# A change to a kernel

A Trainium2 kernel in raw Bass. Each change is traced through the code before it is run; then its result is given, and at the end why.

## The inputs

From the reference program:

~~~python
kernel_name = 'mk_dlrm_tower_d1_rec_r8_456d15'
~~~

The reference program's inputs, by name, type and shape:

~~~text
dense_ctx: float32 [2048, 16]
ids: int32 [2048, 39]
tbl_0: float32 [1000, 16]
tbl_1: float32 [1000, 16]
tbl_2: float32 [12500, 16]
tbl_3: float32 [1000, 16]
tbl_4: float32 [12500, 16]
tbl_5: float32 [1250, 16]
tbl_6: float32 [1000, 16]
tbl_7: float32 [12500, 16]
tbl_8: float32 [1000, 16]
tbl_9: float32 [125000, 16]
tbl_10: float32 [125000, 16]
tbl_11: float32 [12500, 16]
tbl_12: float32 [12500, 16]
tbl_13: float32 [125000, 16]
tbl_14: float32 [125000, 16]
tbl_15: float32 [125000, 16]
tbl_16: float32 [1250, 16]
tbl_17: float32 [1000, 16]
tbl_18: float32 [12500, 16]
tbl_19: float32 [12500, 16]
tbl_20: float32 [1000, 16]
tbl_21: float32 [1250, 16]
tbl_22: float32 [125000, 16]
tbl_23: float32 [1250, 16]
tbl_24: float32 [1250, 16]
tbl_25: float32 [12500, 16]
tbl_26: float32 [1000, 16]
tbl_27: float32 [125000, 16]
tbl_28: float32 [125000, 16]
tbl_29: float32 [1000, 16]
tbl_30: float32 [125000, 16]
tbl_31: float32 [125000, 16]
tbl_32: float32 [1250, 16]
tbl_33: float32 [1250, 16]
tbl_34: float32 [1000, 16]
tbl_35: float32 [125000, 16]
tbl_36: float32 [1000, 16]
tbl_37: float32 [125000, 16]
tbl_38: float32 [1000, 16]
W_top1: float32 [208, 512]
b_top1: float32 [512]
W_top2: float32 [512, 256]
b_top2: float32 [256]
W_top3: float32 [256, 1]
L0_rec_W0: float32 [128, 1521]
L0_rec_b0: float32 [128]
L0_rec_W1: float32 [128, 2496]
L0_rec_b1: float32 [128]
~~~

## The kernel

This version passes the check below. Lines that stand in the diff are not repeated here, as marked.

~~~python
# ... lines 1 to 8 stand in the diff
AX_X = mybir.AxisListType.X
P = 128
B, F, D = 2048, 39, 16
H1, OUT = 64, 128
TILES = B // P
HALVES = 2
DH = D // HALVES
COLS = P * DH
BANK = 512
NBANK = COLS // BANK
# ... lines 19 to 42 stand in the diff
        def ps(name, shape):
            return ctx.enter_context(nc.psum_tensor(name, shape, F32))
        def sem(name):
            return ctx.enter_context(nc.semaphore(name))
# ... lines 47 to 87 stand in the diff
        x_staged = sem("x_staged")
        x_written = [sem(f"x_written{h}") for h in range(HALVES)]
        x_loaded = [sem(f"x_loaded{j}") for j in range(NX)]
# ... lines 91 to 102 stand in the diff
        h2_ready = sem("h2_ready")
# ... lines 104 to 111 stand in the diff
            rows = x_dram[i, h]
            return bass.AP(rows.tensor, rows.offset + base * COLS, [[COLS, F], [step * COLS, GROUPS], [1, COLS]])
        def s_view(i, h, k):
            rows = x_dram[i, h]
            return bass.AP(rows.tensor, rows.offset + k * COLS, [[0, UY], [RX * COLS, VX], [1, COLS]])
        def t_view(i, h, j):
            rows = y_dram[i, h]
# ... lines 119 to 127 stand in the diff
            def write_x(i):
# ... lines 129 to 143 stand in the diff
                sp.dma_start(y_dram[i, h], l0_out[0:H1, h, :]).then_inc(y_written[h], 16)
            def load_t(i, h):
                sp.wait_ge(y_written[h], 16 * (i + 1))
                for j in range(RY):
                    sp.dma_start(t_tiles[:, h, j, :], t_view(i, h, j)).then_inc(t_loaded[h][j], 16)
# ... lines 149 to 189 stand in the diff
                pool.wait_ge(x_transposed, i * HALVES)
                gather(i)
        @block.tensor
        def _(pe):
            emb_v = emb[:].rearrange("p (f d) -> p f d", d=D)
            def transpose_x(i):
                pe.wait_ge(gathered, (i + 1) * (16 * F))
                pe.sem_inc(transpose_begun, 1)
                for h in range(HALVES):
                    for d in range(DH):
# ... lines 200 to 243 stand in the diff
                    for kt, feat in enumerate((feat_a, feat_b)):
                        last = nc.tensor.matmul(head_banks[m], wt1_sb[:, kt, m * P:(m + 1) * P], feat[:, cols],
                                                start=(kt == 0), stop=(kt == 1))
                    last.then_inc(h1_summed, 1)
            def head2(q):
                pe.wait_ge(h1_ready, M1 * (q + 1))
                for m in range(M2):
                    if q > 0:
                        pe.wait_ge(h2_ready, M2 * (q - 1) + m + 1)
                    for kt in range(M1):
                        last = nc.tensor.matmul(head_banks[M1 + m], wt2_sb[:, kt, m * P:(m + 1) * P],
                                                h1_sb[:, q % 2, kt, :], start=(kt == 0), stop=(kt == M1 - 1))
# ... lines 256 to 273 stand in the diff
                if 1 <= q <= QB:
                    head2(q - 1)
                if q >= 2:
                    head3(q - 2)
        @block.scalar
        def _(act):
# ... lines 280 to 314 stand in the diff
                for m in range(M1):
                    act.wait_ge(h1_summed, M1 * q + m + 1)
                    nc.scalar.activation(h1_sb[:, q % 2, m, :], head_banks[m], ACT.Relu,
                                         bias=bt1_sb[:, m:m + 1]).then_inc(h1_ready, 1)
            def take2(q):
                if q >= 2:
                    act.wait_ge(y_summed, q - 1)
                for m in range(M2):
                    act.wait_ge(h2_summed, M2 * q + m + 1)
                    nc.scalar.activation(h2_sb[:, q % 2, m, :], head_banks[M1 + m], ACT.Relu,
                                         bias=bt2_sb[:, m:m + 1]).then_inc(h2_ready, 1)
            for q in range(QB + 1):
                if q < QB:
                    take1(q)
                if q >= 1:
# ... lines 330 to 358 stand in the diff
                nc.vector.tensor_reduce(feat_b[H1:P, bass.ds(i * P, P)], rows, AX_X, ALU.add).then_inc(reduced0, 1)
            def reduce1(i):
# ... lines 361 to 385 stand in the diff
                                      head_banks[M1 + M2][0:1, :]).then_inc(y_ready, 1)
def shifts(j, r):
# ... lines 388 to 397 stand in the diff
                    continue
                seen.add((min(h, m), max(h, m)))
                forward[r * GROUPS + g, n] = h * F + m
                if h != m:
                    backward[r * GROUPS + g, n] = m * F + h
# ... lines 403 to 413 stand in the diff
def rows_or_zero(w, place):
    laid = np.zeros(place.shape + (w.shape[0],), w.dtype)
    laid[place >= 0] = w.T[place[place >= 0]]
    return laid
def kernel(**inputs):
    import concourse.bacc as bacc
# ... lines 420 to 436 stand in the diff
        "wt2": a["W_top2"].reshape(M1, P, HID2).transpose(1, 0, 2),
        "bt2": a["b_top2"].reshape(M2, P).T,
        "wt3": a["W_top3"].reshape(M2, P).T,
        "ident": np.eye(P, dtype=np.float32),
    }
    arrays |= {f"tbl_{f}": a[f"tbl_{f}"] for f in range(F)}
    arrays = {f"in_{name}": np.ascontiguousarray(x) for name, x in arrays.items()}
    nc = bacc.Bacc("TRN2", target_bir_lowering=False, num_devices=1)
# ... lines 445 to 451 stand in the diff
    return result.results[0]["out_y"]
~~~

## The check

Each version is built for the chip and then run in the instruction-level simulator with its race detector on. The run must end, and the outputs must be finite and agree with the reference within bounds. A version can fail by a data race, a semaphore race, a deadlock, NaN or inf, wrong values, a read of memory that it has not written, or a refusal by the build. The simulator fills memory that was never written with NaN and refuses most reads of bytes that still belong to an earlier tile.

## Change 1, to the kernel above

~~~diff
--- before.py
+++ after.py
@@ -1,8 +1,10 @@
+from collections import namedtuple
 from contextlib import ExitStack
 import concourse.bass as bass
 import numpy as np
 from concourse import mybir
 F32 = mybir.dt.float32
+F32R = mybir.dt.float32r
 I32 = mybir.dt.int32
 ALU = mybir.AluOpType
 ACT = mybir.ActivationFunctionType
@@ -19,24 +21,40 @@
 GROUPS = 3
 P0 = GROUPS * F
 SHIFT_BASE_STEP = [(0, 0), (35, 5), (4, 22), (0, 5), (28, 0)]
-PAIRS = [(0, 1), (0, 3), (0, 2), (1, 2), (1, 4), (3, 4), (2, 4)]
 NX = len(SHIFT_BASE_STEP)
-N0 = len(PAIRS)
 XROWS = max(b + s * (GROUPS - 1) for b, s in SHIFT_BASE_STEP) + F
 COPIES = [(at, min(F, XROWS - at)) for at in range(0, XROWS, F)]
 RY, RX, UY, VX = 4, 5, 16, 8
-N1 = RY * RX
-NZ = 6
-REDUCE_AT = 10
+STEPS0 = [(None, [(0, 2), (1, 2)]), (None, [(1, 4), (2, 4)]), ([(3, 4)], [(0, 1), (0, 3)])]
+STEPS1 = [([(k, 0), (k, 1)], [(k, 2), (k, 3)]) for k in range(RX)]
+REDUCE_AT = 2
+NPLAIN = NSPLIT = 2
 HID1, HID2 = 512, 256
 M1, M2 = HID1 // P, HID2 // P
 QB = B // BANK
-BASE = N0
-PER_TILE = 2 * (N0 + N1)
-AT_L0_ODD, AT_L1_EVEN, AT_L0_EVEN, AT_L1_ODD = 0, N0, N0 + N1, 2 * N0 + N1
-AT_L1_LAST = N0 + N1
-assert PER_TILE % NZ == 0
-def interaction_kernel(nc, *, dense_t, ids, tables, w0a, w0b, b0, w1, b1, wt1, bt1, wt2, bt2, wt3, ident, out):
+TILES_PER_Q = TILES // QB
+Count = namedtuple("Count", "units plains splits")
+def size(steps):
+    splits = sum(split is not None for split, _ in steps)
+    return Count(len(steps) + splits, len(steps), splits)
+def plus(*counts):
+    return Count(*(sum(column) for column in zip(*counts)))
+C0, C1 = size(STEPS0), size(STEPS1)
+PROLOGUE = Count(0, 0, 0)
+L0_ODD = C0
+L1_EVEN = plus(C0, C0)
+L0_EVEN = L1_LAST = plus(C0, C0, C1)
+L1_ODD = plus(C0, C0, C1, C0)
+PER_TILE = plus(C0, C0, C1, C1)
+assert PER_TILE.plains % NPLAIN == 0 and PER_TILE.splits % NSPLIT == 0
+def before(i, turn):
+    return Count(*(i * per + at for per, at in zip(PER_TILE, turn)))
+def products_of(steps, split):
+    return [pair for step in steps for pair in (step[0] if split else step[1]) or ()]
+PLAIN0, SPLIT0 = products_of(STEPS0, False), products_of(STEPS0, True)
+PLAIN1, SPLIT1 = products_of(STEPS1, False), products_of(STEPS1, True)
+def interaction_kernel(nc, *, dense_t, ids, tables, w0_plain, w0_split, b0, w1_plain, w1_split, b1,
+                       wt1, bt1, wt2, bt2, wt3, ident, out):
     with ExitStack() as ctx:
         def sb(name, shape, dt=F32):
             return ctx.enter_context(nc.sbuf_tensor(name, shape, dt))
@@ -47,41 +65,55 @@
         x_dram = nc.dram_tensor("x_rows", [TILES, HALVES, XROWS, COLS], F32, kind="Internal").ap()
         y_dram = nc.dram_tensor("y_rows", [TILES, HALVES, H1, COLS], F32, kind="Internal").ap()
         ident_sb = sb("ident_sb", [P, P])
-        ids_all = sb("ids_all", [P, TILES * F], I32)
         ids_now = sb("ids_now", [P, F], I32)
         emb = sb("emb", [P, F * D])
-        x_stage = sb("x_stage", [F, HALVES, COLS])
+        x_stage = sb("x_stage", [P, COLS])
         x_tiles = sb("x_tiles", [P0, NX, COLS])
         s_tiles = sb("s_tiles", [P, HALVES, RX, COLS])
         t_tiles = sb("t_tiles", [P, HALVES, RY, COLS])
-        z_ring = sb("z_ring", [P, NZ, COLS])
+        plain_ring = sb("plain_ring", [P, NPLAIN, 2, COLS])
+        split_whole = sb("split_whole", [P, 2, COLS])
+        high_ring = sb("high_ring", [P, NSPLIT, 2, COLS], F32R)
+        low_ring = sb("low_ring", [P, NSPLIT, 2, COLS], F32R)
         l0_out = sb("l0_out", [P, HALVES, COLS])
         l1_out = sb("l1_out", [P, HALVES, COLS])
-        w0_sb = sb("w0_sb", [P0, N0 * OUT])
-        w0b_sb = sb("w0b_sb", [P0, N0 * OUT])
-        w1_sb = sb("w1_sb", [P, N1, OUT])
+        w0_sb = sb("w0_sb", [P0, len(PLAIN0), OUT])
+        w0_high = sb("w0_high", [P0, len(SPLIT0), OUT], F32R)
+        w0_low = sb("w0_low", [P0, len(SPLIT0), OUT], F32R)
+        w1_sb = sb("w1_sb", [P, len(PLAIN1), OUT])
+        w1_high = sb("w1_high", [P, len(SPLIT1), OUT], F32R)
+        w1_low = sb("w1_low", [P, len(SPLIT1), OUT], F32R)
         b0_sb = sb("b0_sb", [P, 1])
         b1_sb = sb("b1_sb", [P, 1])
         feat_a = sb("feat_a", [P, B])
         feat_b = sb("feat_b", [P, B])
-        wt1_sb = sb("wt1_sb", [P, 2, HID1])
-        wt2_sb = sb("wt2_sb", [P, M1, HID2])
         wt3_sb = sb("wt3_sb", [P, M2])
         bt1_sb = sb("bt1_sb", [P, M1])
         bt2_sb = sb("bt2_sb", [P, M2])
-        h1_sb = z_ring[:, 0:4, :].rearrange("p (b m) (q c) -> p b (m q) c", b=2, c=BANK)
-        h2_sb = z_ring[:, 4:6, :].rearrange("p b (m c) -> p b m c", c=BANK)
-        y_sb = sb("y_sb", [1, B])
+        w0_plain_in = plain_ring[0:P0, 0, :, :].rearrange("p a c -> p (a c)")[:, 0:2 * len(PLAIN0) * OUT]
+        w0_plain_in = w0_plain_in.rearrange("p (o n c) -> p o n c", o=2, c=OUT)
+        w0_split_in = plain_ring[0:P0, 1, :, :].rearrange("p a c -> p (a c)")[:, 0:2 * len(SPLIT0) * OUT]
+        w0_split_in = w0_split_in.rearrange("p (o n c) -> p o n c", o=2, c=OUT)
+        w1_split_in = l1_out[:].rearrange("p a c -> p (a c)")[:, 0:len(SPLIT1) * OUT]
+        w1_split_in = w1_split_in.rearrange("p (n c) -> p n c", c=OUT)
+        wt1_sb = s_tiles[:, 0, 0, :].rearrange("p (a c) -> p a c", c=HID1)
+        wt2_sb = s_tiles[:, 0, 1, :].rearrange("p (a c) -> p a c", c=HID2)
+        h1_sb = plain_ring[:].rearrange("p b m (q c) -> p b (m q) c", c=BANK)
+        h2_sb = split_whole[:].rearrange("p b (m c) -> p b m c", c=BANK)
+        y_sb = l1_out[0:1, :, :].rearrange("p a c -> p (a c)")
         ps_x = ps("ps_x", [P, HALVES, COLS])
         ps_0 = ps("ps_0", [P, COLS])
         ps_1 = ps("ps_1", [P, COLS])
+        head_banks = [acc[:, q * BANK:(q + 1) * BANK]
+                      for acc in (ps_x[:, 0, :], ps_x[:, 1, :], ps_0, ps_1) for q in range(2)]
         consts_in = sem("consts_in")
         ids_in = sem("ids_in")
-        ids_copied = sem("ids_copied")
         gathered = sem("gathered")
         gather_begun = sem("gather_begun")
         transpose_begun = sem("transpose_begun")
-        w0_summed = sem("w0_summed")
+        weights_summed = sem("weights_summed")
+        weights_high = sem("weights_high")
+        weights_split = sem("weights_split")
         feat_zeroed = sem("feat_zeroed")
         dense_in = sem("dense_in")
         x_transposed = sem("x_transposed")
@@ -91,12 +123,16 @@
         s_loaded = [[sem(f"s_loaded{h}_{k}") for k in range(RX)] for h in range(HALVES)]
         t_loaded = [[sem(f"t_loaded{h}_{j}") for j in range(RY)] for h in range(HALVES)]
         y_written = [sem(f"y_written{h}") for h in range(HALVES)]
-        products_formed = sem("products_formed")
-        products_used = sem("products_used")
+        units_formed = sem("units_formed")
+        highs_formed = sem("highs_formed")
+        lows_formed = sem("lows_formed")
+        plains_used = sem("plains_used")
+        splits_used = sem("splits_used")
         l0_evacuated = sem("l0_evacuated")
         l1_evacuated = sem("l1_evacuated")
         reduced0 = sem("reduced0")
         reduced1 = sem("reduced1")
+        head_weights_in = sem("head_weights_in")
         h1_summed = sem("h1_summed")
         h1_ready = sem("h1_ready")
         h2_summed = sem("h2_summed")
@@ -104,8 +140,10 @@
         y_summed = sem("y_summed")
         y_ready = sem("y_ready")
         y_out = sem("y_out")
-        CONSTS = 11
-        head_banks = [acc[:, q * BANK:(q + 1) * BANK] for acc in (ps_0, ps_1, ps_x[:, 0, :], ps_x[:, 1, :]) for q in range(2)]
+        consts = ((ident_sb, ident), (w0_plain_in, w0_plain), (w0_split_in, w0_split), (b0_sb, b0),
+                  (w1_split_in, w1_split), (w1_sb, w1_plain), (b1_sb, b1), (wt3_sb, wt3), (bt1_sb, bt1),
+                  (bt2_sb, bt2))
+        CONSTS_LANDED = 16 * len(consts)
         block = ctx.enter_context(nc.Block())
         def x_view(i, h, j):
             base, step = SHIFT_BASE_STEP[j]
@@ -119,9 +157,7 @@
             return bass.AP(rows.tensor, rows.offset + j * COLS, [[RY * COLS, UY], [0, VX], [1, COLS]])
         @block.sync
         def _(sp):
-            sp.dma_start(ids_all[:], ids).then_inc(ids_in, 16)
-            for dst, src in ((ident_sb, ident), (w0_sb, w0a), (w0b_sb, w0b), (b0_sb, b0), (w1_sb, w1), (b1_sb, b1),
-                             (wt1_sb, wt1), (wt2_sb, wt2), (wt3_sb, wt3), (bt1_sb, bt1), (bt2_sb, bt2)):
+            for dst, src in consts:
                 sp.dma_start(dst[:], src).then_inc(consts_in, 16)
             sp.wait_ge(feat_zeroed, 1)
             sp.dma_start(feat_b[0:D, :], dense_t).then_inc(dense_in, 16)
@@ -129,15 +165,16 @@
                 for h in range(HALVES):
                     sp.wait_ge(x_staged, 2 * i + h + 1)
                     for at, count in COPIES:
-                        sp.dma_start(x_dram[i, h, at:at + count], x_stage[0:count, h, :]).then_inc(x_written[h], 16)
+                        sp.dma_start(x_dram[i, h, at:at + count], x_stage[h * 64:h * 64 + count, :])\
+                            .then_inc(x_written[h], 16)
             def load_x(i, h):
                 sp.wait_ge(x_written[h], 16 * len(COPIES) * (i + 1))
-                for j in range(NX):
+                for j in (2, 0, 1, 4, 3):
                     sp.dma_start(x_tiles[:, j, :], x_view(i, h, j)).then_inc(x_loaded[j], 16)
-            def load_s(i, h, free_from=None):
+            def load_s(i, h, turn=None):
                 for k in range(RX):
-                    if free_from is not None:
-                        sp.wait_ge(products_formed, free_from + RY * (k + 1))
+                    if turn is not None:
+                        sp.wait_ge(units_formed, turn.units + 2 * (k + 1))
                     sp.dma_start(s_tiles[:, h, k, :], s_view(i, h, k)).then_inc(s_loaded[h][k], 16)
             def write_y(i, h):
                 sp.wait_ge(l0_evacuated, 2 * i + h + 1)
@@ -149,41 +186,42 @@
             write_x(0)
             load_x(0, 0)
             load_s(0, 0)
-            sp.wait_ge(products_formed, BASE)
+            sp.wait_ge(units_formed, C0.units)
             load_x(0, 1)
-            load_s(0, 1)
             write_y(0, 0)
             load_t(0, 0)
+            load_s(0, 1)
             write_y(0, 1)
             load_t(0, 1)
             with sp.Fori(0, TILES - 1) as i:
-                base = i * PER_TILE + BASE
                 write_x(i + 1)
-                sp.wait_ge(products_formed, base + AT_L1_EVEN)
+                sp.wait_ge(units_formed, before(i, L1_EVEN).units)
                 load_x(i + 1, 0)
-                load_s(i + 1, 0, base + AT_L1_EVEN)
+                load_s(i + 1, 0, before(i, L1_EVEN))
                 write_y(i + 1, 0)
                 load_t(i + 1, 0)
-                sp.wait_ge(products_formed, base + AT_L1_ODD)
+                sp.wait_ge(units_formed, before(i, L1_ODD).units)
                 load_x(i + 1, 1)
-                load_s(i + 1, 1, base + AT_L1_ODD)
+                load_s(i + 1, 1, before(i, L1_ODD))
                 write_y(i + 1, 1)
                 load_t(i + 1, 1)
+            sp.wait_ge(units_formed, before(TILES - 1, L1_LAST).units)
+            sp.dma_start(wt1_sb, wt1).then_inc(head_weights_in, 16)
+            sp.dma_start(wt2_sb, wt2).then_inc(head_weights_in, 16)
             sp.wait_ge(y_ready, QB)
-            sp.dma_start(out.rearrange("b o -> o b"), y_sb[:]).then_inc(y_out, 16)
+            sp.dma_start(out.rearrange("b o -> o b"), y_sb).then_inc(y_out, 16)
             sp.wait_ge(y_out, 16)
         @block.gpsimd
         def _(pool):
             def gather(i):
-                nc.gpsimd.tensor_copy(ids_now[:], ids_all[:, bass.ds(i * F, F)]).then_inc(ids_copied, 1)
-                pool.wait_ge(ids_copied, i + 1)
+                pool.dma_start(ids_now[:], ids[i]).then_inc(ids_in, 16)
+                pool.wait_ge(ids_in, (i + 1) * 16)
                 pool.sem_inc(gather_begun, 1)
                 for f in range(F):
                     nc.gpsimd.indirect_dma_start(
                         out=emb[:, f * D:(f + 1) * D], out_offset=None, in_=tables[f],
                         in_offset=bass.IndirectOffsetOnAxis(ap=ids_now[:, f:f + 1], axis=0),
                     ).then_inc(gathered, 16)
-            pool.wait_ge(ids_in, 16)
             gather(0)
             with pool.Fori(1, TILES) as i:
                 pool.wait_ge(gathered, i * (16 * F))
@@ -200,44 +238,69 @@
                         last = nc.tensor.transpose(ps_x[0:F, h, d * P:(d + 1) * P], emb_v[:, :, h * DH + d],
                                                    ident_sb[:])
                     last.then_inc(x_transposed, 1)
-            def products(acc, weights, rows, start, count, slot):
-                for n in range(count):
-                    pe.wait_ge(products_formed, start + (n + 1))
+            def plain(acc, weights, unit, slot, rows, first, last):
+                for n in range(len(unit)):
                     for q in range(COLS // BANK):
                         cols = slice(q * BANK, (q + 1) * BANK)
-                        last = nc.tensor.matmul(acc[:, cols], weights(n), z_ring[0:rows, (slot + n) % NZ, cols],
-                                                start=(n == 0), stop=(n == count - 1))
-                    last.then_inc(products_used, 1)
-            def layer0(start, slot):
-                products(ps_0, lambda n: w0_sb[:, n * OUT:(n + 1) * OUT], P0, start, N0, slot)
-            def layer1(start, slot):
-                products(ps_1, lambda n: w1_sb[:, n, :], P, start, N1, slot)
-            pe.wait_ge(consts_in, 16 * CONSTS)
+                        mm = nc.tensor.matmul(acc[:, cols], weights[:, n, :], plain_ring[0:rows, slot, n, cols],
+                                              start=(first and n == 0), stop=(last and n == len(unit) - 1))
+                mm.then_inc(plains_used, 1)
+            def split(acc, high, low, unit, slot, rows, last):
+                for n in range(len(unit)):
+                    passes = ((high, high_ring), (low, high_ring), (high, low_ring))
+                    for m, (weights, ring) in enumerate(passes):
+                        for q in range(COLS // BANK):
+                            cols = slice(q * BANK, (q + 1) * BANK)
+                            mm = nc.tensor.matmul(acc[:, cols], weights[:, n, :], ring[0:rows, slot, n, cols],
+                                                  start=False, stop=(last and n == len(unit) - 1 and m == 2))
+                mm.then_inc(splits_used, 1)
+            def layer(acc, steps, rows, whole, high, low, done, turn):
+                at = at_split = plains = splits = units = 0
+                for step, (split_unit, plain_unit) in enumerate(steps):
+                    end = step == len(steps) - 1
+                    units += 1 if split_unit is None else 2
+                    pe.wait_ge(units_formed, done.units + units)
+                    plain(acc, whole[:, at:at + len(plain_unit), :], plain_unit, (turn.plains + plains) % NPLAIN,
+                          rows, step == 0, end and split_unit is None)
+                    at += len(plain_unit)
+                    plains += 1
+                    if split_unit is not None:
+                        pe.wait_ge(lows_formed, done.splits + (splits + 1))
+                        cut = slice(at_split, at_split + len(split_unit))
+                        split(acc, high[:, cut, :], low[:, cut, :], split_unit, (turn.splits + splits) % NSPLIT,
+                              rows, end)
+                        at_split += len(split_unit)
+                        splits += 1
+            def layer0(i, turn):
+                layer(ps_0, STEPS0, P0, w0_sb, w0_high, w0_low, before(i, turn), turn)
+            def layer1(i, turn):
+                layer(ps_1, STEPS1, P, w1_sb, w1_high, w1_low, before(i, turn), turn)
+            pe.wait_ge(consts_in, CONSTS_LANDED)
             transpose_x(0)
-            pe.wait_ge(w0_summed, 1)
-            layer0(0, 0)
+            pe.wait_ge(weights_split, 2)
+            layer0(0, PROLOGUE)
             with pe.Fori(0, TILES - 1) as i:
-                base = i * PER_TILE + BASE
+                pe.wait_ge(l0_evacuated, i * HALVES + 1)
+                layer0(i, L0_ODD)
                 pe.wait_ge(x_staged, (i + 1) * HALVES)
                 transpose_x(i + 1)
-                pe.wait_ge(l0_evacuated, i * HALVES + 1)
-                layer0(base + AT_L0_ODD, BASE + AT_L0_ODD)
                 pe.wait_ge(l1_evacuated, i * HALVES + 1)
-                layer1(base + AT_L1_EVEN, BASE + AT_L1_EVEN)
+                layer1(i, L1_EVEN)
                 pe.wait_ge(l0_evacuated, i * HALVES + 2)
-                layer0(base + AT_L0_EVEN, BASE + AT_L0_EVEN)
+                layer0(i, L0_EVEN)
                 pe.wait_ge(l1_evacuated, i * HALVES + 2)
-                layer1(base + AT_L1_ODD, BASE + AT_L1_ODD)
+                layer1(i, L1_ODD)
             i = TILES - 1
-            base = i * PER_TILE + BASE
             pe.wait_ge(l0_evacuated, i * HALVES + 1)
-            layer0(base + AT_L0_ODD, BASE + AT_L0_ODD)
+            layer0(i, L0_ODD)
             pe.wait_ge(l1_evacuated, i * HALVES + 1)
-            layer1(base + AT_L1_EVEN, BASE + AT_L1_EVEN)
+            layer1(i, L1_EVEN)
             pe.wait_ge(l1_evacuated, i * HALVES + 2)
-            layer1(base + AT_L1_LAST, BASE + AT_L1_LAST)
+            layer1(i, L1_LAST)
             def head1(q):
                 cols = slice(q * BANK, (q + 1) * BANK)
+                pe.wait_ge(reduced0, TILES_PER_Q * (q + 1))
+                pe.wait_ge(reduced1, TILES_PER_Q * (q + 1) + 1)
                 for m in range(M1):
                     if q > 0:
                         pe.wait_ge(h1_ready, M1 * (q - 1) + m + 1)
@@ -256,18 +319,18 @@
                     last.then_inc(h2_summed, 1)
             def head3(q):
                 pe.wait_ge(h2_ready, M2 * (q + 1))
-                if q > 0:
+                if q == 0:
+                    pe.wait_ge(l1_evacuated, TILES * HALVES + 1)
+                else:
                     pe.wait_ge(y_ready, q)
                 for kt in range(M2):
                     last = nc.tensor.matmul(head_banks[M1 + M2][0:1, :], wt3_sb[:, kt:kt + 1],
                                             h2_sb[:, q % 2, kt, :], start=(kt == 0), stop=(kt == M2 - 1))
                 last.then_inc(y_summed, 1)
             pe.wait_ge(dense_in, 16)
-            pe.wait_ge(reduced0, TILES)
-            pe.wait_ge(reduced1, TILES)
+            pe.wait_ge(head_weights_in, 32)
+            pe.wait_ge(x_staged, TILES * HALVES)
             pe.wait_ge(l0_evacuated, TILES * HALVES)
-            pe.wait_ge(l1_evacuated, TILES * HALVES + 1)
-            pe.wait_ge(x_staged, TILES * HALVES)
             for q in range(QB + 2):
                 if q < QB:
                     head1(q)
@@ -280,35 +343,77 @@
             def stage_x(i):
                 for h in range(HALVES):
                     act.wait_ge(x_transposed, i * HALVES + h + 1)
-                    nc.scalar.activation(x_stage[:, h, :], ps_x[0:F, h, :], ACT.Copy).then_inc(x_staged, 1)
-            def evacuate0(h, used):
-                act.wait_ge(products_used, used)
+                    nc.scalar.activation(x_stage[h * 64:h * 64 + F, :], ps_x[0:F, h, :], ACT.Copy)\
+                        .then_inc(x_staged, 1)
+            def high(steps, rows, done, turn, which):
+                unit = [split for split, _ in steps if split is not None][which]
+                formed = 0
+                for split, _ in [step for step in steps]:
+                    formed += 1
+                    if split is not None:
+                        if which == 0:
+                            break
+                        which -= 1
+                        formed += 1
+                order = [split for split, _ in steps if split is not None].index(unit)
+                act.wait_ge(units_formed, done.units + formed)
+                if not isinstance(done.splits, int) or done.splits + order >= NSPLIT:
+                    act.wait_ge(splits_used, done.splits + (order + 1 - NSPLIT))
+                n = len(unit)
+                nc.scalar.activation(high_ring[0:rows, (turn.splits + order) % NSPLIT, 0:n, :],
+                                     split_whole[0:rows, 0:n, :], ACT.Copy).then_inc(highs_formed, 1)
+            def highs0(i, turn):
+                for which in range(C0.splits):
+                    high(STEPS0, P0, before(i, turn), turn, which)
+            def high1(i, turn, which):
+                high(STEPS1, P, before(i, turn), turn, which)
+            def evacuate0(i, h, turn):
+                done = before(i, turn)
+                act.wait_ge(splits_used, done.splits + C0.splits)
                 nc.scalar.activation(l0_out[:, h, :], ps_0[:], ACT.Relu, bias=b0_sb[:]).then_inc(l0_evacuated, 1)
-            def evacuate1(h, used):
-                act.wait_ge(products_used, used)
+            def evacuate1(i, h, turn):
+                done = before(i, turn)
+                act.wait_ge(splits_used, done.splits + C1.splits)
                 nc.scalar.activation(l1_out[:, h, :], ps_1[:], ACT.Relu, bias=b1_sb[:]).then_inc(l1_evacuated, 1)
             act.sem_inc(l1_evacuated, 1)
-            act.wait_ge(consts_in, 16 * CONSTS)
+            act.wait_ge(consts_in, CONSTS_LANDED)
+            nc.scalar.activation(w1_high[:], w1_split_in, ACT.Copy).then_inc(weights_high, 1)
+            act.wait_ge(weights_summed, 2)
+            nc.scalar.activation(w0_high[:], w0_split_in[:, 0, :, :], ACT.Copy).then_inc(weights_high, 1)
             stage_x(0)
-            evacuate0(0, BASE)
+            highs0(0, PROLOGUE)
+            evacuate0(0, 0, PROLOGUE)
             with act.Fori(0, TILES - 1) as i:
-                base = i * PER_TILE + BASE
+                highs0(i, L0_ODD)
+                high1(i, L1_EVEN, 0)
+                evacuate0(i, 1, L0_ODD)
                 for h in range(HALVES):
                     act.wait_ge(x_written[h], (i + 1) * (16 * len(COPIES)))
                 stage_x(i + 1)
-                evacuate0(1, base + AT_L0_ODD + N0)
-                evacuate1(0, base + AT_L1_EVEN + N1)
+                for which in range(1, C1.splits):
+                    high1(i, L1_EVEN, which)
+                act.wait_ge(reduced1, i + 1)
+                evacuate1(i, 0, L1_EVEN)
+                highs0(i, L0_EVEN)
+                high1(i, L1_ODD, 0)
                 act.wait_ge(y_written[0], (i + 1) * 16)
                 act.wait_ge(reduced0, i + 1)
-                evacuate0(0, base + AT_L0_EVEN + N0)
-                evacuate1(1, base + AT_L1_ODD + N1)
+                evacuate0(i, 0, L0_EVEN)
+                for which in range(1, C1.splits):
+                    high1(i, L1_ODD, which)
+                evacuate1(i, 1, L1_ODD)
                 act.wait_ge(y_written[1], (i + 1) * 16)
-                act.wait_ge(reduced1, i + 1)
             i = TILES - 1
-            base = i * PER_TILE + BASE
-            evacuate0(1, base + AT_L0_ODD + N0)
-            evacuate1(0, base + AT_L1_EVEN + N1)
-            evacuate1(1, base + AT_L1_LAST + N1)
+            highs0(i, L0_ODD)
+            high1(i, L1_EVEN, 0)
+            evacuate0(i, 1, L0_ODD)
+            for which in range(1, C1.splits):
+                high1(i, L1_EVEN, which)
+            act.wait_ge(reduced1, i + 1)
+            evacuate1(i, 0, L1_EVEN)
+            for which in range(C1.splits):
+                high1(i, L1_LAST, which)
+            evacuate1(i, 1, L1_LAST)
             def take1(q):
                 if q >= 2:
                     act.wait_ge(h2_summed, M2 * (q - 1))
@@ -330,29 +435,54 @@
                     take2(q - 1)
         @block.vector
         def _(dve):
-            def layer0(start, slot, i, h):
-                ready = set()
-                for n, (a, b) in enumerate(PAIRS):
-                    for j in (a, b):
-                        if j not in ready:
-                            dve.wait_ge(x_loaded[j], (i * HALVES + h + 1) * 16)
-                            ready.add(j)
-                    form(z_ring[0:P0, (slot + n) % NZ, :], x_tiles[:, a, :], x_tiles[:, b, :], start, n)
-            def form(z, a, b, start, n):
-                if not isinstance(start, int) or start + n >= NZ:
-                    dve.wait_ge(products_used, start + (n + 1 - NZ))
-                nc.vector.tensor_tensor(z, a, b, ALU.mult).then_inc(products_formed, 1)
-            def layer1(start, slot, i, h, reductions=()):
-                for n in range(N1):
-                    k, j = divmod(n, RY)
-                    if j == 0:
-                        dve.wait_ge(s_loaded[h][k], (i + 1) * 16)
-                    if k == 0:
-                        dve.wait_ge(t_loaded[h][j], (i + 1) * 16)
-                    form(z_ring[:, (slot + n) % NZ, :], s_tiles[:, h, k, :], t_tiles[:, h, j, :], start, n)
-                    if n == REDUCE_AT:
-                        for reduce in reductions:
-                            reduce()
+            def form(out, unit, left, right, done):
+                def operand(tiles, indices):
+                    if len(set(indices)) == 1:
+                        one = tiles[:, indices[0], :].unsqueeze(1)
+                        return one if len(indices) == 1 else one.broadcast_to([one.shape[0], 2, COLS])
+                    return tiles[:, indices[0]:indices[1] + 1:indices[1] - indices[0], :]
+                nc.vector.tensor_tensor(out[:, 0:len(unit), :], operand(left, [a for a, _ in unit]),
+                                        operand(right, [b for _, b in unit]), ALU.mult).then_inc(units_formed, 1)
+            def layer(steps, rows, left, right, done, turn, arrived, between=None):
+                plains = splits = 0
+                for step, (split_unit, plain_unit) in enumerate(steps):
+                    if split_unit is not None:
+                        arrived(split_unit)
+                        if not isinstance(done.splits, int) or done.splits + splits >= 1:
+                            dve.wait_ge(lows_formed, done.splits + splits)
+                        form(split_whole[0:rows], split_unit, left, right, done)
+                    arrived(plain_unit)
+                    if not isinstance(done.plains, int) or done.plains + plains >= NPLAIN:
+                        dve.wait_ge(plains_used, done.plains + (plains + 1 - NPLAIN))
+                    form(plain_ring[0:rows, (turn.plains + plains) % NPLAIN], plain_unit, left, right, done)
+                    plains += 1
+                    if split_unit is not None:
+                        n = len(split_unit)
+                        slot = (turn.splits + splits) % NSPLIT
+                        splits += 1
+                        dve.wait_ge(highs_formed, done.splits + splits)
+                        nc.vector.tensor_tensor(low_ring[0:rows, slot, 0:n, :], split_whole[0:rows, 0:n, :],
+                                                high_ring[0:rows, slot, 0:n, :].bitcast(F32),
+                                                ALU.subtract).then_inc(lows_formed, 1)
+                    if step == REDUCE_AT and between is not None:
+                        between()
+            def layer0(i, turn, tile, h):
+                waited = set()
+                def arrived(unit):
+                    for j in sorted({j for pair in unit for j in pair} - waited):
+                        dve.wait_ge(x_loaded[j], (tile * HALVES + h + 1) * 16)
+                        waited.add(j)
+                layer(STEPS0, P0, x_tiles, x_tiles, before(i, turn), turn, arrived)
+            def layer1(i, turn, h, between=None):
+                waited = set()
+                def arrived(unit):
+                    for k, j in unit:
+                        if ("s", k) not in waited:
+                            dve.wait_ge(s_loaded[h][k], (i + 1) * 16)
+                        if ("t", j) not in waited:
+                            dve.wait_ge(t_loaded[h][j], (i + 1) * 16)
+                        waited.update((("s", k), ("t", j)))
+                layer(STEPS1, P, s_tiles[:, h], t_tiles[:, h], before(i, turn), turn, arrived, between)
             def reduce0(i):
                 dve.wait_ge(l0_evacuated, (i + 1) * HALVES)
                 rows = l0_out[H1:P, :, :].rearrange("p h (d b) -> p b (h d)", b=P)
@@ -361,25 +491,37 @@
                 dve.wait_ge(l1_evacuated, (i + 1) * HALVES + 1)
                 rows = l1_out[:].rearrange("p h (d b) -> p b (h d)", b=P)
                 nc.vector.tensor_reduce(feat_a[:, bass.ds(i * P, P)], rows, AX_X, ALU.add).then_inc(reduced1, 1)
-            def batch_tile(i, reductions):
-                base = i * PER_TILE + BASE
-                layer0(base + AT_L0_ODD, BASE + AT_L0_ODD, i, 1)
-                layer1(base + AT_L1_EVEN, BASE + AT_L1_EVEN, i, 0, reductions)
-                layer0(base + AT_L0_EVEN, BASE + AT_L0_EVEN, i + 1, 0)
-                layer1(base + AT_L1_ODD, BASE + AT_L1_ODD, i, 1)
+            def reduce_both(i):
+                reduce1(i - 1)
+                reduce0(i)
+            def batch_tile(i, between):
+                layer0(i, L0_ODD, i, 1)
+                layer1(i, L1_EVEN, 0, between)
+                layer0(i, L0_EVEN, i + 1, 0)
+                layer1(i, L1_ODD, 1)
             nc.vector.memset(feat_b[0:H1, :], 0.0).then_inc(feat_zeroed, 1)
-            dve.wait_ge(consts_in, 16 * CONSTS)
-            nc.vector.tensor_tensor(w0_sb[:], w0_sb[:], w0b_sb[:], ALU.add).then_inc(w0_summed, 1)
-            layer0(0, 0, 0, 0)
-            batch_tile(0, [lambda: reduce0(0)])
+            dve.wait_ge(consts_in, CONSTS_LANDED)
+            nc.vector.tensor_tensor(w0_sb[:], w0_plain_in[:, 0], w0_plain_in[:, 1], ALU.add).then_inc(weights_summed, 1)
+            nc.vector.tensor_tensor(w0_split_in[:, 0], w0_split_in[:, 0], w0_split_in[:, 1],
+                                    ALU.add).then_inc(weights_summed, 1)
+            dve.wait_ge(weights_high, 1)
+            nc.vector.tensor_tensor(w1_low[:], w1_split_in, w1_high[:].bitcast(F32), ALU.subtract)\
+                .then_inc(weights_split, 1)
+            dve.wait_ge(weights_high, 2)
+            nc.vector.tensor_tensor(w0_low[:], w0_split_in[:, 0], w0_high[:].bitcast(F32), ALU.subtract)\
+                .then_inc(weights_split, 1)
+            dve.wait_ge(weights_split, 2)
+            dve.sem_inc(reduced1, 1)
+            layer0(0, PROLOGUE, 0, 0)
+            batch_tile(0, lambda: reduce0(0))
             with dve.Fori(1, TILES - 1) as i:
-                batch_tile(i, [lambda: reduce1(i - 1), lambda: reduce0(i)])
+                batch_tile(i, lambda: reduce_both(i))
             i = TILES - 1
-            base = i * PER_TILE + BASE
-            layer0(base + AT_L0_ODD, BASE + AT_L0_ODD, i, 1)
-            layer1(base + AT_L1_EVEN, BASE + AT_L1_EVEN, i, 0, [lambda: reduce1(i - 1), lambda: reduce0(i)])
-            layer1(base + AT_L1_LAST, BASE + AT_L1_LAST, i, 1)
+            layer0(i, L0_ODD, i, 1)
+            layer1(i, L1_EVEN, 0, lambda: reduce_both(i))
+            layer1(i, L1_LAST, 1)
             reduce1(i)
+            dve.wait_ge(reduced1, TILES + 1)
             for q in range(QB):
                 dve.wait_ge(y_summed, q + 1)
                 nc.vector.tensor_copy(y_sb[:, q * BANK:(q + 1) * BANK],
@@ -388,10 +530,11 @@
     base, step = SHIFT_BASE_STEP[j]
     return [(r + base + step * g) % F for g in range(GROUPS)]
 def layer0_rows():
-    forward = np.full((P0, N0), -1)
-    backward = np.full((P0, N0), -1)
+    pairs = PLAIN0 + SPLIT0
+    forward = np.full((P0, len(pairs)), -1)
+    backward = np.full((P0, len(pairs)), -1)
     seen = set()
-    for n, (a, b) in enumerate(PAIRS):
+    for n, (a, b) in enumerate(pairs):
         for r in range(F):
             for g, (h, m) in enumerate(zip(shifts(a, r), shifts(b, r))):
                 if (min(h, m), max(h, m)) in seen:
@@ -403,11 +546,11 @@
     assert len(seen) == F * (F + 1) // 2
     return forward, backward
 def layer1_rows():
-    place = np.full((P, N1), -1)
+    pairs = PLAIN1 + SPLIT1
+    place = np.full((P, len(pairs)), -1)
     for p in range(P):
         u, v = divmod(p, VX)
-        for n in range(N1):
-            k, j = divmod(n, RY)
+        for n, (k, j) in enumerate(pairs):
             if RX * v + k < F:
                 place[p, n] = (RY * u + j) * F + RX * v + k
     return place
@@ -420,17 +563,20 @@
     from concourse.bass_utils import run_bass_kernel_spmd
     a = {name: np.asarray(x) for name, x in inputs.items()}
     forward, backward = layer0_rows()
+    w0 = np.stack([rows_or_zero(a["L0_rec_W0"], place) for place in (forward, backward)], axis=1)
+    w1 = rows_or_zero(a["L0_rec_W1"], layer1_rows())
     w_top1 = np.zeros((P, 2, HID1), a["W_top1"].dtype)
     w_top1[:, 0] = a["W_top1"][H1:H1 + OUT]
     w_top1[0:D, 1] = a["W_top1"][H1 + OUT:]
     w_top1[H1:, 1] = a["W_top1"][0:H1]
     arrays = {
         "dense_t": a["dense_ctx"].T,
-        "ids": a["ids"].reshape(TILES, P, F).transpose(1, 0, 2).reshape(P, TILES * F),
-        "w0a": rows_or_zero(a["L0_rec_W0"], forward).reshape(P0, N0 * OUT),
-        "w0b": rows_or_zero(a["L0_rec_W0"], backward).reshape(P0, N0 * OUT),
+        "ids": a["ids"].reshape(TILES, P, F),
+        "w0_plain": w0[:, :, :len(PLAIN0)],
+        "w0_split": w0[:, :, len(PLAIN0):],
         "b0": a["L0_rec_b0"].reshape(P, 1),
-        "w1": rows_or_zero(a["L0_rec_W1"], layer1_rows()),
+        "w1_plain": w1[:, :len(PLAIN1)],
+        "w1_split": w1[:, len(PLAIN1):],
         "b1": a["L0_rec_b1"].reshape(P, 1),
         "wt1": w_top1,
         "bt1": a["b_top1"].reshape(M1, P).T,
@@ -445,7 +591,7 @@
     aps = {name: nc.dram_tensor(name, x.shape, mybir.dt.from_np(x.dtype), kind="ExternalInput").ap()
            for name, x in arrays.items()}
     out = nc.dram_tensor("out_y", (B, 1), F32, kind="ExternalOutput").ap()
-    names = ("dense_t", "ids", "w0a", "w0b", "b0", "w1", "b1", "wt1", "bt1", "wt2", "bt2", "wt3", "ident")
+    names = ("dense_t", "ids", "w0_plain", "w0_split", "b0", "w1_plain", "w1_split", "b1", "wt1", "bt1", "wt2", "bt2", "wt3", "ident")
     interaction_kernel(nc, tables=[aps[f"in_tbl_{f}"] for f in range(F)], out=out,
                        **{name: aps[f"in_{name}"] for name in names})
     result = run_bass_kernel_spmd(nc, [arrays], core_ids=[0])
~~~

### Trace

1. The diff by hunk.
- Header: `F32R`, `namedtuple`. `PAIRS` becomes `STEPS0`, and layer 1 becomes `STEPS1`, with `Count(units, plains, splits)`.
- SBUF: `ids_all`, `z_ring`, `w0b_sb` and the own buffers of wt1, wt2 and `y_sb` go. `plain_ring`, `split_whole`, `high_ring`, `low_ring` and high/low weights come. Staging and head buffers become views.
- PSUM: `head_banks` is reordered to ps_x, ps_0, ps_1.
- Semaphores: units, highs, lows, plains, splits, weights and `head_weights_in`.
- Sync: constants, `x_stage` at partition 64h, load order, waits in units, late wt1/wt2.
- Pool: ids per tile.
- PE: plain and split passes, transposes after L0_ODD, later head waits.
- Scalar: `high`, new evacuation order. Vector: paired forms, low parts, reductions.
- Host: weights rearranged.

2. Counts. C0 has 3 steps and 1 split: (4, 3, 1). C1: (10, 5, 5). PER_TILE = (28, 16, 12), even in plains and splits, so slots taken from `turn` alone agree in every tile. Starts: L0_ODD (4,3,1), L1_EVEN (8,6,2), L0_EVEN (18,11,7), L1_ODD (22,14,8), end (32,19,13) = C0 + PER_TILE. The seven layer 0 pairs are the old seven; layer 1 has 10 plain and 10 split. Consistent.

3. Does SBUF fit? Bytes per partition: ident 512, ids_now 156, emb 2496, x_stage 4096 (7260); x_tiles 20480 (27740); s_tiles 40960 (68700); t_tiles 32768 (101468); plain_ring 16384 (117852); split_whole 8192 (126044); high and low rings 32768 (158812); l0_out and l1_out 16384 (175196); w0 3072+512+512 (179292); three w1 buffers 15360 (194652); feat_a and feat_b 16384 (211036); biases and wt3 40 (211076). The Trainium skill's SBUF page gives about 208 KiB usable. About 1,750 bytes remain, more than rounding of six small tensors takes. PSUM is 4+2+2 = 8 banks.

4. View shapes. `w0_plain_in` needs 2·6·128 = 1536 of 2048 floats; `w0_split_in` 256; `w1_split_in` 1280 of 2048; wt1 2·512 and wt2 4·256 fill 1024 each; `h1_sb` is [P,2,4,512], `h2_sb` [P,2,2,512], `y_sb` [1,2048]. The host's stack on axis 1 gives [117,2,N,128], matching.

5. Can staged weights be overwritten early? Vector sums both w0 parts; Scalar waits `weights_summed` 2 before the w0 high part; Vector waits `weights_high` 2, subtracts, then waits `weights_split` 2 before the first form into plain_ring. The w1 staging in l1_out is read by `w1_high` and `w1_low`. The first `evacuate1` waits `reduced1` 1, which is `dve.sem_inc(reduced1, 1)` after `weights_split` 2. PE also waits `weights_split` 2, so every weight is complete.

6. Operands. For (0,2),(1,2), left is slice 0:2 and right broadcasts tile 2; (0,1),(0,3) takes right 1:4:2, tiles 1 and 3; the single (3,4) gets one unsqueezed axis. Scalar writes `x_stage` at partitions 64..102 from PSUM 0..38. Matmuls pair F32R with F32R and F32 with F32; all write F32 PSUM, 512 columns per bank. Only the first plain of a layer has `start`, separately for each bank; splits use `start=False` and add. high+low covers the value up to the low·low term, so precision should hold.

7. Are ring slots reused early? Plain index p waits `plains_used` p-1, so index p-2 is finished: for p=2 that is 1. `split_whole` has one slot: before split s Vector waits `lows_formed` s; each low waited for its high, so both readers are done. High s waits `splits_used` s-1; low s follows high s, so the low slot is free too. `high` computes formed = 3 for STEPS0 and 2k+1 for STEPS1, exactly the split unit. At i=0, L0_ODD's wait is 0, harmless because split 1 is the first use of slot 1.

8. Can Scalar's order deadlock? In L0_ODD it forms high 1, then high1(L1_EVEN,0), before `evacuate0(i,1)`. That needs Vector's ninth unit: `s_loaded[0][0]`, loaded before `write_y(i,0)`, and t 0,1 of half 0, loaded after it, not after the odd evacuation. Split index 2 wants `splits_used` 1, already there from the prologue. Then `stage_x(i+1)` needs PE's transpose, behind L0_ODD and the gather only. Vector stops meanwhile at the low of step 1 and resumes after staging. At step 2 `reduce1(i-1)` wants `l1_evacuated` 2i+1 and `reduce0(i)` wants `l0_evacuated` 2i+2, both earlier in Scalar's stream. `evacuate1(i,0)` wants `reduced1` i+1: initial 1 plus i reductions.

9. The later half: high1(L1_ODD,0), index 8, wants `splits_used` 7, all of L1_EVEN; its plain index 14 wants `plains_used` 13, inside L0_EVEN. t of half 1 follows `evacuate0(i,1)`, earlier. `evacuate0(i,0,L0_EVEN)` wants `y_written[0]` and `reduced0` i+1, both available. PE's L1_ODD waits `l1_evacuated` 2i+2, from `evacuate1(i,0)`. No cycle for i = 0, 7 or 14. At 15, `evacuate1(15,0)` wants `reduced1` 16 = 1 + reduce1(0..14).

10. Tile loads. x of i+1 half 0 waits 28i+8 units: L0_ODD is fully formed. s row k waits two more units per k, both its split and plain. After k=4 the count is 18 and t half 0 is free. Half 1 repeats with 22..32. The prologue's `load_x(0,1)` waits 4. Two x_stage halves are guarded by `x_written[h]`. The wt1/wt2 DMAs wait 438 units, the end of L1_EVEN in tile 15, the last use of s half 0.

11. ids: `ids_now` is refilled only after `gathered` i·16·39, when all prior gathers have landed; `ids_in` (i+1)·16 precedes the new ones, with one such DMA in flight.

12. Head. ps_x: `x_staged` 32. ps_0: `l0_evacuated` 32. Bank 6 in ps_1: `l1_evacuated` 33 before head3(0). head1(3) wants `reduced0` 16 and `reduced1` 17. h1 over plain_ring is written after `h1_summed`, behind every PE ring read. h2 over split_whole follows all lows. y copies into l1_out follow `reduced1` 17, after the last reduction's read.

13. Forecast: no fault stands. The riskiest new access is the staging inside plain_ring and l1_out, closed by `dve.wait_ge(weights_split, 2)` and the `reduced1` seed. Remaining doubt lies in the margin of about 1,750 bytes and the builder's treatment of F32R operands.

Verdict before the run: it passes the check (chance of passing: 80 in 100).

### Result

The version passed the check.

## Why change 1 passed

A near version failed with a data race:

~~~text
RaceCondition: Single-core race (core 0)
WRITE(l1_out) without proper synchronization with prior op READ(l1_out) which is DVE instruction #677, but this WRITE is only synchronized with DVE instructions through #676.
Prior Instruction I-1955 : DVE TensorReduce wait:S[l1_evacuated]>=33 out=[dt.float32@feat_a_set+1920:[[2048, 128], [1, 128]]] in=[dt.float32@l1_out_set:[[2048, 128], [1, 128], [128, 16]]] op=AluOpType.add axis=AxisListType.X  update:S[reduced1]++1
Current Instruction I-1957 : DVE TensorCopy wait:S[y_summed]>=1 out=[dt.float32@l1_out_set:[[2048, 1], [1, 512]]] in=[dt.float32@ps_1_set:[[1024, 1], [1, 512]]]  update:S[y_ready]++1
~~~

From that version to this one:

~~~diff
--- before.py
+++ after.py
@@ -522,4 +522,5 @@
             layer1(i, L1_LAST, 1)
             reduce1(i)
+            dve.wait_ge(reduced1, TILES + 1)
             for q in range(QB):
                 dve.wait_ge(y_summed, q + 1)
~~~

The tightest place is the reuse of `l1_out` as the output row: `y_sb = l1_out[0:1, :, :]...`. The last reduction, `reduce1(i)` for tile 15, may still be reading `l1_out` when the Vector stream reaches the `y_sb` copies.

Nothing else in the printed code orders the first copy behind it. The copy waits `y_summed` 1, signalled by `head3(0)`. Before that, PE has passed `head1(0)` to `head1(2)`, whose largest wait on `reduced1` is 4·3+1 = 13. Only `head1(3)` asks for 17, and PE issues it after `head3(0)`.

The line `dve.wait_ge(reduced1, TILES + 1)` closes this: the seed 1 plus 16 reductions make 17.

The near version lacks exactly that line. Its message names the pair: I-1955, the `TensorReduce` writing `feat_a` from column 1920 = 15·128, and I-1957, the `TensorCopy` into `l1_out`, "only synchronized with DVE instructions through #676" while the reduction is #677. The rule, taken from the message, is that program order between two Vector compute instructions does not count as synchronization for a write over the earlier instruction's read. The Trainium skill's VectorE page measures the read-after-write case, not this one.

Before the change `y_sb` was its own buffer, and PE waited `reduced1` for all `TILES` before the head. Harm on a chip from the near version: not run.

The trace in hindsight. The forecast was right. Step 12 decided it: "y copies into l1_out follow `reduced1` 17, after the last reduction's read", the very line the near version lacks. Step 13 nevertheless named the weight staging as the riskiest access and gave this one no weight.

Step 8 is false in "behind L0_ODD and the gather only": PE also passes `pe.wait_ge(x_staged, (i + 1) * HALVES)` before `transpose_x(i + 1)`. The `stage_x(i)` calls already meet it, so no cycle follows.

The passed check settles the two doubts of step 13 for the build and the simulator: the computed margin of about 1,750 bytes and the F32R operands. It settles nothing about the chip.

To carry over. When a buffer becomes a view of another buffer, check that a wait (direct or through other engines) or an explicit drain orders the first write under the new name behind the last reader under the old name, even when both run on the same Vector queue.
